# A change to a kernel

A Trainium2 kernel in raw Bass. Each change is traced through the code before it is run; then its result is given, and at the end why.

## The inputs

From the reference program:

~~~python
kernel_name = 'mk_flamingo_gated_d1_seqx_r8_543a25'
~~~

The reference program's inputs, by name, type and shape:

~~~text
x: float32 [128, 64, 128]
ctx_1024: float32 [128, 64, 128]
mask_BxSxS2_bk1: bool [128, 64, 64]
g_xattn: float32 [1]
g_ffn: float32 [1]
L0_xattn_Wq: float32 [128, 128]
L0_xattn_bq: float32 [128]
L0_xattn_Wk: float32 [128, 128]
L0_xattn_bk: float32 [128]
L0_xattn_Wv: float32 [128, 128]
L0_xattn_bv: float32 [128]
L0_ffn_gate_w: float32 [8, 128]
L0_ffn_w1: float32 [8, 128, 128]
L0_ffn_w2: float32 [8, 128, 128]
L0_ffn_w3: float32 [8, 128, 128]
L0_ffn_sw1: float32 [128, 128]
L0_ffn_sw2: float32 [128, 128]
L0_ffn_sw3: float32 [128, 128]
L0_ffn_expert_bias: float32 [8]
~~~

## The kernel

This version passes the check below.

~~~python
from contextlib import ExitStack
import numpy as np
import concourse.bass as bass
from concourse import mybir
F32 = mybir.dt.float32
F32R = mybir.dt.float32r
U8 = mybir.dt.uint8
ALU = mybir.AluOpType
ACT = mybir.ActivationFunctionType
X = mybir.AxisListType.X
P = 128
BATCHES, SEQ, DIM = 128, 64, 128
EXPERTS, TOP_K = 8, 2
TOKENS = BATCHES * SEQ
TILE = P
TILES = 4
GROUP = TILES * TILE
GROUPS = TOKENS // GROUP
PAIR = TILE // SEQ
HALVES = 2
PER_HALF = EXPERTS // HALVES
SHARED = EXPERTS
SHARED_COLS = 2 * DIM + EXPERTS
EPS = 1e-5
SCALE = float(np.float32(1.0) / np.sqrt(np.float32(DIM)))
MASKED = -1e9 / SCALE
W13 = 0
W2 = W13 + 2 * EXPERTS * DIM
WSH = W2 + EXPERTS * DIM
WSH2 = WSH + SHARED_COLS
WCOLS = WSH2 + DIM
class Queue:
    def __init__(self):
        self.steps = []
        self.seen = {}
    def wait(self, *marks):
        for sem, value in marks:
            if self.seen.get(id(sem), 0) < value:
                self.seen[id(sem)] = value
                self.steps.append(lambda eng, s=sem, v=value: eng.wait_ge(s.handle, v))
    def do(self, instruction):
        self.steps.append(instruction)
    def make(self, sem, instruction, by=1):
        sem.value += by
        self.steps.append(lambda eng: instruction(eng).then_inc(sem.handle, by))
        return (sem, sem.value)
    def play(self, eng):
        for step in self.steps:
            step(eng)
class Counter:
    def __init__(self, handle):
        self.handle = handle
        self.value = 0
class Slot:
    def __init__(self, ap):
        self.ap = ap
        self.readers = []
def build(nc, x, ctx_t, mask, w_qkv, b_qk, bv_row, bias_row, gates, w_moe, out):
    stack = ExitStack()
    with stack:
        def sb(name, shape, dt=F32):
            return stack.enter_context(nc.sbuf_tensor(name, shape, dt))
        def sem(name):
            return Counter(stack.enter_context(nc.semaphore(name)))
        def ring(name, n, shape, dt=F32):
            whole = sb(name, [P, n] + shape, dt)
            return [Slot(whole[:, i]) for i in range(n)]
        rows = sb("rows", [P, GROUPS * TILES, DIM])
        ctx_in = ring("ctx_in", 3, [GROUP])
        ctx_hi, ctx_lo = ring("ctx_hi", 2, [GROUP], F32R), ring("ctx_lo", 2, [GROUP], F32R)
        normed = ring("normed", 2, [TILES, DIM])
        nT_hi, nT_lo = ring("nT_hi", 2, [GROUP], F32R), ring("nT_lo", 2, [GROUP], F32R)
        qT, kT = ring("qT", 2, [GROUP]), ring("kT", 2, [GROUP])
        vals = ring("vals", 3, [TILES, DIM])
        scores = ring("scores", 2, [TILES, SEQ])
        probs = ring("probs", 2, [TILES, SEQ])
        diag = ring("diag", 2, [TILES, TILE])
        diagT = ring("diagT", 2, [TILES, TILE])
        y_sb = ring("y_sb", 1, [GROUP])
        act = ring("act", 3, [PER_HALF, DIM])
        hid = ring("hid", 4, [PER_HALF, DIM])
        raw = sb("raw", [P, WCOLS])
        w_hi, w_lo = sb("w_hi", [P, WCOLS], F32R), sb("w_lo", [P, WCOLS], F32R)
        hT_hi, hT_lo = sb("hT_hi", [P, EXPERTS + 2, GROUP], F32R), sb("hT_lo", [P, EXPERTS + 2, GROUP], F32R)
        qkv_raw = sb("qkv_raw", [P, 3 * DIM])
        qkv_hi, qkv_lo = sb("qkv_hi", [P, 3 * DIM], F32R), sb("qkv_lo", [P, 3 * DIM], F32R)
        bqk = sb("bqk", [P, 2])
        bv_all = sb("bv_all", [P, DIM])
        bias_all = sb("bias_all", [P, EXPERTS])
        gate_in, gate_t = sb("gate_in", [P, 2]), sb("gate_t", [P, 2])
        mask_sb = sb("mask_sb", [P, GROUPS * TILES, SEQ], U8)
        keep = sb("keep", [P, GROUPS * TILES, SEQ], U8)
        ident = sb("ident", [P, P])
        lower, upper = sb("lower", [P, TILES, EXPERTS, EXPERTS]), sb("upper", [P, TILES, EXPERTS, EXPERTS])
        own_half, gate_own = sb("own_half", [P, PAIR]), sb("gate_own", [P, PAIR])
        neg_half = sb("neg_half", [P, TILES])
        stats = ring("stats", 2, [TILES, 6])
        moments = ring("moments", 2, [TILES, 2])
        var_eps, rstd = ring("var_eps", 2, [TILES]), ring("rstd", 2, [TILES])
        row_max, row_sum, row_inv = ring("row_max", 2, [TILES]), ring("row_sum", 2, [TILES]), ring("row_inv", 2, [TILES])
        row_scale = ring("row_scale", 2, [TILES, PAIR])
        th = ring("th", 2, [TILES, EXPERTS])
        sig = ring("sig", 2, [TILES, EXPERTS])
        ranked = ring("ranked", 2, [TILES, EXPERTS])
        over, least = ring("over", 2, [TILES, EXPERTS, EXPERTS]), ring("least", 2, [TILES, EXPERTS, EXPERTS])
        rank, chosen = ring("rank", 2, [TILES, EXPERTS]), ring("chosen", 2, [TILES, EXPERTS])
        s1, s2 = ring("s1", 2, [TILES, EXPERTS]), ring("s2", 2, [TILES, EXPERTS])
        banks = [Slot(stack.enter_context(nc.psum_tensor(f"bank{i}", [P, GROUP], F32))[:, :]) for i in range(8)]
        x_in = [sem(f"x_in{g}") for g in range(GROUPS)]
        ctx_come = [sem(f"ctx_come{i}") for i in range(3)]
        small_in, mask_in, w_in, qkv_in, gates_in = (sem(n) for n in ("small_in", "mask_in", "w_in", "qkv_in", "gates_in"))
        ident_made, tri_made, half_made, own_made, fill_made = (
            sem(n) for n in ("ident_made", "tri_made", "half_made", "own_made", "fill_made"))
        keep_made, tanh_g, gate_own_made, qkv_split_hi, qkv_split_lo, w_split_hi, w_split_lo = (
            sem(n) for n in ("keep_made", "tanh_g", "gate_own_made", "qkv_split_hi", "qkv_split_lo", "w_split_hi", "w_split_lo"))
        stats_made, moments_made, eps_added, rstd_made, normed_made = (
            sem(n) for n in ("stats_made", "moments_made", "eps_added", "rstd_made", "normed_made"))
        ctx_hi_made, ctx_lo_made = sem("ctx_hi_made"), sem("ctx_lo_made")
        nT_done, nT_hi_made, nT_lo_made = sem("nT_done"), sem("nT_hi_made"), sem("nT_lo_made")
        k_done, v_done, q_done = sem("k_done"), sem("v_done"), sem("q_done")
        k_made, v_made, q_made = sem("k_made"), sem("v_made"), sem("q_made")
        scores_done, scores_made, max_made, shifted, exp_made = (
            sem(n) for n in ("scores_done", "scores_made", "max_made", "shifted", "exp_made"))
        sum_made, inv_made, scale_made, diag_made = (sem(n) for n in ("sum_made", "inv_made", "scale_made", "diag_made"))
        diagT_done, diagT_made, attn_done, rows_made = (
            sem(n) for n in ("diagT_done", "diagT_made", "attn_done", "rows_made"))
        up_done, gate_done, act_made, prod_made, hid_made = (
            sem(n) for n in ("up_done", "gate_done", "act_made", "prod_made", "hid_made"))
        sh_done, sh_act_made, th_made, sh_hid_made = (sem(n) for n in ("sh_done", "sh_act_made", "th_made", "sh_hid_made"))
        sig_made, ranked_made, over_made, least_made, tie_made, rank_made, chosen_made, s1_made, s2_made = (
            sem(n) for n in ("sig_made", "ranked_made", "over_made", "least_made", "tie_made", "rank_made",
                             "chosen_made", "s1_made", "s2_made"))
        hT_done, hT_hi_made, hT_lo_made = sem("hT_done"), sem("hT_hi_made"), sem("hT_lo_made")
        y_done, y_made, yT_done, result_made = sem("y_done"), sem("y_made"), sem("yT_done"), sem("result_made")
        stored = sem("stored")
        sp, pe, dve, act_q, pool = Queue(), Queue(), Queue(), Queue(), Queue()
        row_of = lambda g: rows[:, TILES * g:TILES * (g + 1), :]
        x_tiles = x.rearrange("(t p) d -> p t d", p=P)
        out_tiles = out.rearrange("(t p) d -> p t d", p=P)
        x_there, ctx_there = {}, {}
        def load_x(g):
            x_there[g] = sp.make(x_in[g], lambda e: e.dma_start(row_of(g), x_tiles[:, TILES * g:TILES * (g + 1), :]), 16)
        def load_ctx(g):
            slot = ctx_in[g % 3]
            sp.wait(*slot.readers)
            ctx_there[g] = sp.make(ctx_come[g % 3], lambda e: e.dma_start(slot.ap, ctx_t[:, g * GROUP:(g + 1) * GROUP]), 16)
        load_x(0)
        load_ctx(0)
        qkv_there = sp.make(qkv_in, lambda e: e.dma_start(qkv_raw[:, :], w_qkv), 16)
        sp.make(small_in, lambda e: e.dma_start(bqk[:, :], b_qk), 16)
        sp.make(small_in, lambda e: e.dma_start(bv_all[:, :], bv_row.to_broadcast([P, DIM])), 16)
        small_there = sp.make(small_in, lambda e: e.dma_start(bias_all[:, :], bias_row.to_broadcast([P, EXPERTS])), 16)
        gates_there = sp.make(gates_in, lambda e: e.dma_start(gate_in[:, :], gates.to_broadcast([P, 2])), 16)
        load_x(1)
        load_ctx(1)
        mask_there = sp.make(mask_in, lambda e: e.dma_start(mask_sb[:, :, :], mask), 16)
        w_there = sp.make(w_in, lambda e: e.dma_start(raw[:, :], w_moe), 16)
        zeroed = pool.make(ident_made, lambda e: e.memset(ident[:, :], 0.0))
        pool.wait(zeroed)
        ident_there = pool.make(ident_made, lambda e: e.affine_select(
            out=ident[:, :], in_=ident[:, :], compare_op=ALU.not_equal, fill=1.0, base=0, pattern=[[-1, P]],
            channel_multiplier=1))
        half_there = pool.make(half_made, lambda e: e.memset(neg_half[:, :], -0.5))
        half_ones = pool.make(own_made, lambda e: e.memset(own_half[:, :], 1.0))
        pool.wait(half_ones)
        for b, (base, step) in enumerate(((SEQ - 1, -1), (-SEQ, 1))):
            own_there = pool.make(own_made, lambda e, b=b, base=base, step=step: e.affine_select(
                out=own_half[:, b:b + 1], in_=own_half[:, b:b + 1], compare_op=ALU.is_ge, fill=0.0, base=base,
                pattern=[[0, 1]], channel_multiplier=step))
        tri_made_ones = [pool.make(tri_made, lambda e, t=t: e.memset(t[:, :, :, :], 1.0)) for t in (lower, upper)]
        pool.wait(*tri_made_ones)
        for t, sign in ((lower, 1), (upper, -1)):
            tri_there = pool.make(tri_made, lambda e, t=t, sign=sign: e.affine_select(
                out=t[:, :, :, :], in_=t[:, :, :, :], compare_op=ALU.is_gt, fill=0.0, base=0,
                pattern=[[0, TILES], [sign, EXPERTS], [-sign, EXPERTS]], channel_multiplier=0))
        act_q.wait(gates_there)
        tanh_there = act_q.make(tanh_g, lambda e: e.activation(gate_t[:, :], gate_in[:, :], ACT.Tanh))
        dve.wait(tanh_there, own_there)
        gate_own_there = dve.make(gate_own_made, lambda e: e.tensor_scalar(
            gate_own[:, :], own_half[:, :], gate_t[:, 0:1], None, ALU.mult))
        def split(hi_queue, lo_queue, there, src, hi, lo, hi_sem, lo_sem):
            hi_queue.wait(*there)
            if hi_queue is act_q:
                hi_there = hi_queue.make(hi_sem, lambda e: e.activation(hi, src, ACT.Copy))
            else:
                hi_there = hi_queue.make(hi_sem, lambda e: e.tensor_copy(hi, src))
            lo_queue.wait(hi_there)
            lo_there = lo_queue.make(lo_sem, lambda e: e.tensor_tensor(lo, src, hi.bitcast(F32), ALU.subtract))
            return hi_there, lo_there
        qkv_split = split(dve, dve, [qkv_there], qkv_raw[:, :], qkv_hi[:, :], qkv_lo[:, :], qkv_split_hi, qkv_split_lo)
        def passes(w_pair, m_pair, out_ap, first=True, last=True):
            order = ((w_pair[0], m_pair[0]), (w_pair[0], m_pair[1]), (w_pair[1], m_pair[0]))
            return [lambda e, w=w, m=m, a=(first and n == 0), b=(last and n == 2): e.matmul(out_ap, w, m, start=a, stop=b)
                    for n, (w, m) in enumerate(order)]
        def run(queue, instructions, sem_=None):
            for ins in instructions[:-1]:
                queue.do(ins)
            if sem_ is None:
                queue.do(instructions[-1])
                return None
            return queue.make(sem_, instructions[-1])
        rstd_there, moments_there, normed_there = {}, {}, {}
        def norm_stats(n, g, rows_there):
            st, mo, ve, rs = (r[n % 2] for r in (stats, moments, var_eps, rstd))
            dve.wait(*rows_there)
            src = row_of(g)
            for t in range(TILES):
                made = dve.make(stats_made, lambda e, t=t: e.bn_stats(st.ap[:, t, :], src[:, t, :]))
            dve.wait(made)
            dve.wait(*mo.readers)
            for t in range(TILES):
                moments_there[n] = dve.make(moments_made, lambda e, t=t: e.bn_aggr(mo.ap[:, t, :], st.ap[:, t, :]))
            pool.wait(moments_there[n], half_there)
            pool.wait(*rs.readers)
            eps_there = pool.make(eps_added, lambda e: e.tensor_scalar(ve.ap, mo.ap[:, :, 1], EPS, None, ALU.add))
            pool.wait(eps_there)
            rstd_there[n] = pool.make(rstd_made, lambda e: e.tensor_tensor(rs.ap, ve.ap, neg_half[:, :], ALU.pow))
        def norm_apply(n, g):
            dst, mo, rs = normed[n % 2], moments[n % 2], rstd[n % 2]
            dve.wait(rstd_there[n])
            dve.wait(*dst.readers)
            src = row_of(g)
            for t in range(TILES):
                normed_there[n] = dve.make(normed_made, lambda e, t=t: e.tensor_scalar(
                    dst.ap[:, t, :], src[:, t, :], mo.ap[:, t, 0:1], rs.ap[:, t:t + 1], ALU.subtract, ALU.mult))
            mo.readers = rs.readers = [normed_there[n]]
        nT_turned = {}
        def norm_turn(n, bank):
            src = normed[n % 2]
            pe.wait(normed_there[n], ident_there)
            pe.wait(*bank.readers)
            nT_turned[n] = run(pe, [lambda e, t=t: e.transpose(bank.ap[:, t * TILE:(t + 1) * TILE], src.ap[:, t, :], ident[:, :])
                                    for t in range(TILES)], nT_done)
            src.readers = [nT_turned[n]]
        nT_there = {}
        def norm_split(n, bank):
            hi, lo = nT_hi[n % 2], nT_lo[n % 2]
            act_q.wait(*hi.readers)
            dve.wait(*lo.readers)
            nT_there[n] = split(act_q, dve, [nT_turned[n]], bank.ap, hi.ap, lo.ap, nT_hi_made, nT_lo_made)
            bank.readers = [nT_there[n][1]]
        nT_bank, q_bank, k_bank, v_bank, s_bank, dT_bank, at_bank = banks[:7]
        ctx_split, q_there, k_there, v_there, exp_there = {}, {}, {}, {}, {}
        scale_there, diag_there, diagT_there, rows_there = {}, {}, {}, {}
        def split_ctx(g):
            hi, lo, src = ctx_hi[g % 2], ctx_lo[g % 2], ctx_in[g % 3]
            act_q.wait(*hi.readers)
            pool.wait(*lo.readers)
            ctx_split[g] = split(act_q, pool, [ctx_there[g]], src.ap, hi.ap, lo.ap, ctx_hi_made, ctx_lo_made)
            src.readers = [ctx_split[g][1]]
        def project_kv(g):
            hi, lo = ctx_hi[g % 2], ctx_lo[g % 2]
            pe.wait(*qkv_split, *ctx_split[g])
            pe.wait(*k_bank.readers)
            w = (qkv_hi[:, DIM:2 * DIM], qkv_lo[:, DIM:2 * DIM])
            k_ready = run(pe, passes(w, (hi.ap, lo.ap), k_bank.ap), k_done)
            pe.wait(*v_bank.readers)
            w = (qkv_hi[:, 2 * DIM:], qkv_lo[:, 2 * DIM:])
            steps = []
            for t in range(TILES):
                at = slice(t * TILE, (t + 1) * TILE)
                steps += passes((hi.ap[:, at], lo.ap[:, at]), w, v_bank.ap[:, t * DIM:(t + 1) * DIM])
            v_ready = run(pe, steps, v_done)
            hi.readers = lo.readers = [v_ready]
            k, v = kT[g % 2], vals[g % 3]
            act_q.wait(k_ready, small_there)
            act_q.wait(*k.readers)
            k_there[g] = act_q.make(k_made, lambda e: e.activation(k.ap, k_bank.ap, ACT.Identity, bias=bqk[:, 1:2]))
            k_bank.readers = [k_there[g]]
            dve.wait(v_ready, small_there)
            dve.wait(*v.readers)
            v_there[g] = dve.make(v_made, lambda e: e.tensor_tensor(
                v.ap, v_bank.ap.rearrange("p (t d) -> p t d", t=TILES),
                bv_all[:, :].unsqueeze(1).to_broadcast([P, TILES, DIM]), ALU.add))
            v_bank.readers = [v_there[g]]
        def project_q(g):
            hi, lo, q = nT_hi[g % 2], nT_lo[g % 2], qT[g % 2]
            pe.wait(*nT_there[g])
            pe.wait(*q_bank.readers)
            q_ready = run(pe, passes((qkv_hi[:, :DIM], qkv_lo[:, :DIM]), (hi.ap, lo.ap), q_bank.ap), q_done)
            hi.readers = lo.readers = [q_ready]
            act_q.wait(q_ready)
            act_q.wait(*q.readers)
            q_there[g] = act_q.make(q_made, lambda e: e.activation(q.ap, q_bank.ap, ACT.Identity, bias=bqk[:, 0:1]))
            q_bank.readers = [q_there[g]]
        max_there, scores_ready = {}, {}
        def make_scores(g):
            q, k = qT[g % 2], kT[g % 2]
            pe.wait(q_there[g], k_there[g])
            pe.wait(*s_bank.readers)
            steps = []
            for t in range(TILES):
                for b in range(PAIR):
                    at = slice(t * TILE + b * SEQ, t * TILE + (b + 1) * SEQ)
                    steps.append(lambda e, at=at, t=t, b=b: e.matmul(
                        s_bank.ap[b * SEQ:(b + 1) * SEQ, t * SEQ:(t + 1) * SEQ], q.ap[:, at], k.ap[:, at],
                        start=True, stop=True))
            scores_ready[g] = run(pe, steps, scores_done)
            q.readers = k.readers = [scores_ready[g]]
        def mask_scores(g):
            sc, mx = scores[g % 2], row_max[g % 2]
            kept = keep[:, TILES * g:TILES * (g + 1), :]
            pool.wait(*sc.readers)
            filled = pool.make(fill_made, lambda e: e.memset(sc.ap, MASKED))
            dve.wait(mask_there)
            keep_there = dve.make(keep_made, lambda e: e.tensor_scalar(
                kept, mask_sb[:, TILES * g:TILES * (g + 1), :], 0.0, None, ALU.is_equal))
            dve.wait(scores_ready[g], filled, keep_there)
            made = dve.make(scores_made, lambda e: e.copy_predicated(
                sc.ap, kept, s_bank.ap[:, :TILES * SEQ].rearrange("p (t k) -> p t k", t=TILES)))
            s_bank.readers = [made]
            dve.wait(made)
            dve.wait(*mx.readers)
            max_there[g] = dve.make(max_made, lambda e: e.reduce_max(mx.ap, sc.ap, X))
            pool.wait(max_there[g])
            off = pool.make(shifted, lambda e: e.tensor_tensor(
                sc.ap, sc.ap, mx.ap.unsqueeze(2).to_broadcast([P, TILES, SEQ]), ALU.subtract))
            mx.readers = [off]
            pr = probs[g % 2]
            act_q.wait(off)
            act_q.wait(*pr.readers)
            exp_there[g] = act_q.make(exp_made, lambda e: e.activation(pr.ap, sc.ap, ACT.Exp, scale=SCALE))
            sc.readers = [exp_there[g]]
        def normalise(g):
            pr, sm, iv, rs, dg = probs[g % 2], row_sum[g % 2], row_inv[g % 2], row_scale[g % 2], diag[g % 2]
            dve.wait(exp_there[g])
            dve.wait(*iv.readers)
            summed = dve.make(sum_made, lambda e: e.reduce_sum(sm.ap, pr.ap, X))
            dve.wait(summed)
            inverted = dve.make(inv_made, lambda e: e.reciprocal(iv.ap, sm.ap))
            dve.wait(inverted, gate_own_there)
            dve.wait(*rs.readers)
            full = [P, TILES, PAIR]
            scale_there[g] = dve.make(scale_made, lambda e: e.tensor_tensor(
                rs.ap, iv.ap.unsqueeze(2).to_broadcast(full), gate_own[:, :].unsqueeze(1).to_broadcast(full), ALU.mult))
            iv.readers = [scale_there[g]]
            pool.wait(scale_there[g])
            pool.wait(*dg.readers)
            full4 = [P, TILES, PAIR, SEQ]
            diag_there[g] = pool.make(diag_made, lambda e: e.tensor_tensor(
                dg.ap.rearrange("p t (b k) -> p t b k", b=PAIR), pr.ap.unsqueeze(2).to_broadcast(full4),
                rs.ap.unsqueeze(3).to_broadcast(full4), ALU.mult))
            pr.readers = rs.readers = [diag_there[g]]
        def turn_probs(g):
            dg, dt = diag[g % 2], diagT[g % 2]
            pe.wait(diag_there[g])
            pe.wait(*dT_bank.readers)
            turned = run(pe, [lambda e, t=t: e.transpose(dT_bank.ap[:, t * TILE:(t + 1) * TILE], dg.ap[:, t, :], ident[:, :])
                              for t in range(TILES)], diagT_done)
            dg.readers = [turned]
            act_q.wait(turned)
            act_q.wait(*dt.readers)
            diagT_there[g] = act_q.make(diagT_made, lambda e: e.activation(
                dt.ap, dT_bank.ap.rearrange("p (t c) -> p t c", t=TILES), ACT.Copy))
            dT_bank.readers = [diagT_there[g]]
        def attend(g):
            dt, v = diagT[g % 2], vals[g % 3]
            pe.wait(diagT_there[g], v_there[g])
            pe.wait(*at_bank.readers)
            attended = run(pe, [lambda e, t=t: e.matmul(at_bank.ap[:, t * DIM:(t + 1) * DIM], dt.ap[:, t, :], v.ap[:, t, :],
                                                        start=True, stop=True) for t in range(TILES)], attn_done)
            dt.readers = v.readers = [attended]
            dve.wait(attended, normed_there[g])
            rows_there[g] = dve.make(rows_made, lambda e: e.tensor_tensor(
                row_of(g), row_of(g), at_bank.ap.rearrange("p (t d) -> p t d", t=TILES), ALU.add))
            at_bank.readers = [rows_there[g]]
        w_split = {}
        def split_weights(c):
            at = slice(c * GROUP, min((c + 1) * GROUP, WCOLS))
            w_split[c] = split(act_q, pool, [w_there], raw[:, at], w_hi[:, at], w_lo[:, at], w_split_hi, w_split_lo)
        for s in range(GROUPS + 3):
            now, last, before, oldest = s, s - 1, s - 2, s - 3
            has = lambda g: 0 <= g < GROUPS
            if s + 2 < GROUPS:
                load_x(s + 2)
                load_ctx(s + 2)
            if has(now):
                norm_stats(now, now, [x_there[now]])
            if has(last):
                norm_turn(last, nT_bank)
                norm_split(last, nT_bank)
            if has(oldest):
                turn_probs(oldest)
            if has(before):
                make_scores(before)
                mask_scores(before)
            if has(now):
                norm_apply(now, now)
                split_ctx(now)
            if has(last):
                project_kv(last)
            if has(before):
                normalise(before)
            if has(last):
                project_q(last)
            if has(oldest):
                attend(oldest)
            if 1 <= s and (s - 1) * GROUP < WCOLS:
                split_weights(s - 1)
        up_banks, gate_banks, hT_banks, y_bank, side_bank = banks[0:2], banks[2:4], banks[4:6], banks[6], banks[7]
        all_weights = [m for pair in w_split.values() for m in pair]
        units = 0
        th_there, sh_act_there, s1_there, s2_there, sh_hid_there = {}, {}, {}, {}, {}
        hid_count = 0
        def shared_layer1(g, pair):
            nonlocal units
            n = GROUPS + g
            hi, lo = nT_hi[n % 2], nT_lo[n % 2]
            u = units
            units += 1
            pe.wait(*nT_there[n], *all_weights)
            ac, hd = act[act_turn(g, pair)], sh_hid[g % 2]
            for i in range(2):
                t = 2 * pair + i
                bank = (up_banks, gate_banks)[i][u % 2]
                at = slice(t * TILE, (t + 1) * TILE)
                out_ap = bank.ap[:, :SHARED_COLS]
                pe.wait(*bank.readers)
                w = slice(WSH, WSH + SHARED_COLS)
                ready = run(pe, passes((hi.ap[:, at], lo.ap[:, at]), (w_hi[:, w], w_lo[:, w]), out_ap), sh_done)
                act_q.wait(ready)
                act_q.wait(*ac.readers)
                if t == 0:
                    act_q.wait(*th[g % 2].readers)
                th_there[g] = act_q.make(th_made, lambda e, bank=bank, t=t: e.activation(
                    th[g % 2].ap[:, t, :], bank.ap[:, 2 * DIM:SHARED_COLS], ACT.Tanh, scale=0.5))
                silu = act_q.make(sh_act_made, lambda e, bank=bank, i=i: e.activation(
                    ac.ap[:, i, :], bank.ap[:, :DIM], ACT.Silu))
                dve.wait(silu)
                if t == 0:
                    dve.wait(*hd.readers)
                sh_hid_there[g] = dve.make(sh_hid_made, lambda e, bank=bank, i=i, t=t: e.tensor_tensor(
                    hd.ap[:, t, :], ac.ap[:, i, :], bank.ap[:, DIM:2 * DIM], ALU.mult))
                bank.readers = [sh_hid_there[g]]
            ac.readers = [sh_hid_there[g]]
        turns = 0
        def act_turn(*_):
            nonlocal turns
            turns += 1
            return (turns - 1) % 3
        sh_hid = ring("sh_hid", 2, [TILES, DIM])
        def route(g):
            i = g % 2
            dve.wait(th_there[g])
            dve.wait(*sig[i].readers)
            a = dve.make(sig_made, lambda e: e.tensor_scalar(sig[i].ap, th[i].ap, 0.5, 0.5, ALU.mult, ALU.add))
            th[i].readers = [a]
            dve.wait(a, small_there)
            b = dve.make(ranked_made, lambda e: e.tensor_tensor(
                ranked[i].ap, sig[i].ap, bias_all[:, :].unsqueeze(1).to_broadcast([P, TILES, EXPERTS]), ALU.add))
            dve.wait(b)
            full = [P, TILES, EXPERTS, EXPERTS]
            other, own = ranked[i].ap.unsqueeze(2).to_broadcast(full), ranked[i].ap.unsqueeze(3).to_broadcast(full)
            dve.wait(*over[i].readers)
            c = dve.make(over_made, lambda e: e.tensor_tensor(over[i].ap, other, own, ALU.is_gt))
            d = dve.make(least_made, lambda e: e.tensor_tensor(least[i].ap, other, own, ALU.is_ge))
            pool.wait(c, d, tri_there)
            f = pool.make(tie_made, lambda e: e.tensor_tensor(over[i].ap, over[i].ap, upper[:, :, :, :], ALU.mult))
            h = pool.make(tie_made, lambda e: e.tensor_tensor(least[i].ap, least[i].ap, lower[:, :, :, :], ALU.mult))
            pool.wait(f, h)
            k = pool.make(tie_made, lambda e: e.tensor_tensor(over[i].ap, over[i].ap, least[i].ap, ALU.add))
            dve.wait(k)
            r = dve.make(rank_made, lambda e: e.reduce_sum(rank[i].ap, over[i].ap, X))
            over[i].readers = [r]
            dve.wait(r)
            ch = dve.make(chosen_made, lambda e: e.tensor_scalar(chosen[i].ap, rank[i].ap, float(TOP_K), None, ALU.is_lt))
            dve.wait(ch)
            dve.wait(*s1[i].readers)
            s1_there[g] = dve.make(s1_made, lambda e: e.tensor_tensor(s1[i].ap, chosen[i].ap, sig[i].ap, ALU.mult))
            sig[i].readers = [s1_there[g]]
            dve.wait(s1_there[g])
            dve.wait(*s2[i].readers)
            s2_there[g] = dve.make(s2_made, lambda e: e.tensor_tensor(s2[i].ap, s1[i].ap, s1[i].ap, ALU.mult))
        hid_there = {}
        def layer1(g, u):
            nonlocal units, hid_count
            t, half = u // HALVES, u % HALVES
            n = GROUPS + g
            hi, lo = nT_hi[n % 2], nT_lo[n % 2]
            at = slice(t * TILE, (t + 1) * TILE)
            up, gt = up_banks[units % 2], gate_banks[units % 2]
            units += 1
            pe.wait(*nT_there[n], *all_weights)
            ready = []
            for m, (bank, made) in enumerate(((up, up_done), (gt, gate_done))):
                c = W13 + (half * 2 + m) * PER_HALF * DIM
                w = slice(c, c + PER_HALF * DIM)
                pe.wait(*bank.readers)
                ready.append(run(pe, passes((hi.ap[:, at], lo.ap[:, at]), (w_hi[:, w], w_lo[:, w]), bank.ap), made))
            if u == TILES * HALVES - 1:
                hi.readers = lo.readers = [ready[1]]
            ac, hd = act[act_turn()], hid[hid_count % 4]
            hid_count += 1
            act_q.wait(ready[0], s1_there[g])
            act_q.wait(*ac.readers)
            for j in range(PER_HALF):
                e_ = half * PER_HALF + j
                silu = act_q.make(act_made, lambda e, j=j, e_=e_: e.activation(
                    ac.ap[:, j, :], up.ap[:, j * DIM:(j + 1) * DIM], ACT.Silu, scale=s1[g % 2].ap[:, t, e_:e_ + 1]))
            up.readers = [silu]
            s1[g % 2].readers = [silu]
            dve.wait(silu, ready[1])
            dve.wait(*hd.readers)
            prod = dve.make(prod_made, lambda e: e.tensor_tensor(
                hd.ap, ac.ap, gt.ap.rearrange("p (j d) -> p j d", j=PER_HALF), ALU.mult))
            ac.readers = gt.readers = [prod]
            pool.wait(prod, s2_there[g])
            es = slice(half * PER_HALF, (half + 1) * PER_HALF)
            hid_there[g, u] = pool.make(hid_made, lambda e: e.tensor_tensor(
                hd.ap, hd.ap, s2[g % 2].ap[:, t, es].unsqueeze(2).to_broadcast([P, PER_HALF, DIM]), ALU.mult))
            s2[g % 2].readers = [hid_there[g, u]]
            waiting.append((hd, hid_there[g, u], slice(half * PER_HALF, (half + 1) * PER_HALF), at, g))
        waiting, turned_count = [], 0
        hT_there = {}
        y_ready = {}
        def turn_hidden():
            nonlocal turned_count
            hd, there, slots, at, g = waiting.pop(0)
            bank = hT_banks[turned_count % 2]
            turned_count += 1
            pe.wait(there)
            pe.wait(*bank.readers)
            turned = run(pe, [lambda e, j=j: e.transpose(bank.ap[:, j * TILE:(j + 1) * TILE], hd.ap[:, j, :], ident[:, :])
                              for j in range(4)], hT_done)
            hd.readers = [turned]
            if at is None:
                hi, lo, src = hT_hi[:, slots, :], hT_lo[:, slots, :], bank.ap
                free = y_ready.get(g - 2)
            else:
                hi, lo, src = hT_hi[:, slots, at], hT_lo[:, slots, at], bank.ap.rearrange("p (j c) -> p j c", j=PER_HALF)
                free = y_ready.get(g - 1)
            if free:
                act_q.wait(free)
                dve.wait(free)
            pair = split(act_q, dve, [turned], src, hi, lo, hT_hi_made, hT_lo_made)
            bank.readers = [pair[1]]
            hT_there[g] = pair
        yT_there = {}
        def layer2(g):
            pe.wait(*hT_there[g])
            pe.wait(*y_bank.readers)
            steps = []
            order = [SHARED] + list(range(EXPERTS))
            for k, e_ in enumerate(order):
                c = WSH2 if e_ == SHARED else W2 + e_ * DIM
                slot = SHARED + g % 2 if e_ == SHARED else e_
                w = slice(c, c + DIM)
                steps += passes((w_hi[:, w], w_lo[:, w]), (hT_hi[:, slot, :], hT_lo[:, slot, :]), y_bank.ap,
                                first=(k == 0), last=(k == len(order) - 1))
            y_ready[g] = run(pe, steps, y_done)
            act_q.wait(y_ready[g], tanh_there)
            act_q.wait(*y_sb[0].readers)
            yT_there[g] = act_q.make(y_made, lambda e: e.activation(y_sb[0].ap, y_bank.ap, ACT.Copy, scale=gate_t[:, 1:2]))
            y_bank.readers = [yT_there[g]]
        def finish(g):
            pe.wait(yT_there[g])
            pe.wait(*side_bank.readers)
            turned = run(pe, [lambda e, t=t: e.transpose(side_bank.ap[:, t * DIM:(t + 1) * DIM],
                                                         y_sb[0].ap[:, t * TILE:(t + 1) * TILE], ident[:, :])
                              for t in range(TILES)], yT_done)
            y_sb[0].readers = [turned]
            dve.wait(turned, normed_there[GROUPS + g])
            made = dve.make(result_made, lambda e: e.tensor_tensor(
                row_of(g), row_of(g), side_bank.ap.rearrange("p (t d) -> p t d", t=TILES), ALU.add))
            side_bank.readers = [made]
            sp.wait(made)
            return sp.make(stored, lambda e: e.dma_start(out_tiles[:, TILES * g:TILES * (g + 1), :], row_of(g)), 16)
        def prepare(g, part):
            if g >= GROUPS:
                return
            n = GROUPS + g
            if part == 0:
                norm_stats(n, g, [rows_there[g]])
            elif part == 1:
                norm_apply(n, g)
            elif part == 2:
                norm_turn(n, side_bank)
                norm_split(n, side_bank)
            elif part == 3:
                shared_layer1(g, 0)
            elif part == 4:
                shared_layer1(g, 1)
                route(g)
                waiting.append((sh_hid[g % 2], sh_hid_there[g], SHARED + g % 2, None, g))
        for part in range(5):
            prepare(0, part)
        for g in range(GROUPS):
            for u in range(TILES * HALVES):
                layer1(g, u)
                if u == 2 and g:
                    layer2(g - 1)
                if u == 3 and g:
                    finish(g - 1)
                if u >= 1:
                    prepare(g + 1, u - 1)
                while len(waiting) > 2:
                    turn_hidden()
        while waiting:
            turn_hidden()
        layer2(GROUPS - 1)
        all_stored = finish(GROUPS - 1)
        sp.wait(all_stored)
        block = stack.enter_context(nc.Block())
        block.sync(sp.play)
        block.tensor(pe.play)
        block.vector(dve.play)
        block.scalar(act_q.play)
        block.gpsimd(pool.play)
def kernel(**inputs):
    import concourse.bacc as bacc
    from concourse.bass_utils import run_bass_kernel_spmd
    a = {k: np.asarray(v) for k, v in inputs.items()}
    down = lambda w: w.transpose(2, 0, 1)
    w1, w3 = (down(a[f"L0_ffn_w{i}"]).reshape(DIM, HALVES, PER_HALF * DIM) for i in (1, 3))
    w13 = np.stack([w1, w3], axis=2).reshape(DIM, -1)
    w_moe = np.concatenate([w13, down(a["L0_ffn_w2"]).reshape(DIM, -1), a["L0_ffn_sw1"].T, a["L0_ffn_sw3"].T,
                            a["L0_ffn_gate_w"].T, a["L0_ffn_sw2"].T], axis=1)
    arrays = {
        "x": a["x"].reshape(TOKENS, DIM),
        "ctx_t": a["ctx_1024"].reshape(TOKENS, DIM).T,
        "mask": a["mask_BxSxS2_bk1"].reshape(TOKENS // TILE, TILE, SEQ).transpose(1, 0, 2),
        "w_qkv": np.concatenate([a[f"L0_xattn_W{n}"].T for n in "qkv"], axis=1),
        "b_qk": np.stack([a["L0_xattn_bq"], a["L0_xattn_bk"]], axis=1),
        "bv_row": a["L0_xattn_bv"].reshape(1, DIM),
        "bias_row": a["L0_ffn_expert_bias"].reshape(1, EXPERTS),
        "gates": np.stack([a["g_xattn"], a["g_ffn"]], axis=1),
        "w_moe": w_moe,
    }
    arrays = {k: np.ascontiguousarray(v) for k, v in arrays.items()}
    nc = bacc.Bacc("TRN2", target_bir_lowering=False, num_devices=1)
    aps = [nc.dram_tensor(k, v.shape, mybir.dt.from_np(v.dtype), kind="ExternalInput").ap() for k, v in arrays.items()]
    out = nc.dram_tensor("out", (TOKENS, DIM), F32, kind="ExternalOutput").ap()
    build(nc, *aps, out)
    r = run_bass_kernel_spmd(nc, [arrays], core_ids=[0])
    return r.results[0]["out"].reshape(BATCHES, SEQ, DIM)
~~~

## The check

Each version is built for the chip and then run in the instruction-level simulator with its race detector on. The run must end, and the outputs must be finite and agree with the reference within bounds. A version can fail by a data race, a semaphore race, a deadlock, NaN or inf, wrong values, a read of memory that it has not written, or a refusal by the build. The simulator fills memory that was never written with NaN and refuses most reads of bytes that still belong to an earlier tile.

## Change 1, to the kernel above

~~~diff
--- before.py
+++ after.py
@@ -58,38 +58,24 @@
 def build(nc, x, ctx_t, mask, w_qkv, b_qk, bv_row, bias_row, gates, w_moe, out):
     stack = ExitStack()
     with stack:
-        def sb(name, shape, dt=F32):
-            return stack.enter_context(nc.sbuf_tensor(name, shape, dt))
+        def sb(name, shape, dt=F32, scope=stack):
+            return scope.enter_context(nc.sbuf_tensor(name, shape, dt))
         def sem(name):
             return Counter(stack.enter_context(nc.semaphore(name)))
-        def ring(name, n, shape, dt=F32):
-            whole = sb(name, [P, n] + shape, dt)
+        def ring(name, n, shape, dt=F32, scope=stack):
+            whole = sb(name, [P, n] + shape, dt, scope)
             return [Slot(whole[:, i]) for i in range(n)]
         rows = sb("rows", [P, GROUPS * TILES, DIM])
-        ctx_in = ring("ctx_in", 3, [GROUP])
-        ctx_hi, ctx_lo = ring("ctx_hi", 2, [GROUP], F32R), ring("ctx_lo", 2, [GROUP], F32R)
         normed = ring("normed", 2, [TILES, DIM])
         nT_hi, nT_lo = ring("nT_hi", 2, [GROUP], F32R), ring("nT_lo", 2, [GROUP], F32R)
-        qT, kT = ring("qT", 2, [GROUP]), ring("kT", 2, [GROUP])
-        vals = ring("vals", 3, [TILES, DIM])
-        scores = ring("scores", 2, [TILES, SEQ])
-        probs = ring("probs", 2, [TILES, SEQ])
-        diag = ring("diag", 2, [TILES, TILE])
-        diagT = ring("diagT", 2, [TILES, TILE])
         y_sb = ring("y_sb", 1, [GROUP])
         act = ring("act", 3, [PER_HALF, DIM])
         hid = ring("hid", 4, [PER_HALF, DIM])
-        raw = sb("raw", [P, WCOLS])
         w_hi, w_lo = sb("w_hi", [P, WCOLS], F32R), sb("w_lo", [P, WCOLS], F32R)
-        hT_hi, hT_lo = sb("hT_hi", [P, EXPERTS + 2, GROUP], F32R), sb("hT_lo", [P, EXPERTS + 2, GROUP], F32R)
-        qkv_raw = sb("qkv_raw", [P, 3 * DIM])
-        qkv_hi, qkv_lo = sb("qkv_hi", [P, 3 * DIM], F32R), sb("qkv_lo", [P, 3 * DIM], F32R)
         bqk = sb("bqk", [P, 2])
         bv_all = sb("bv_all", [P, DIM])
         bias_all = sb("bias_all", [P, EXPERTS])
         gate_in, gate_t = sb("gate_in", [P, 2]), sb("gate_t", [P, 2])
-        mask_sb = sb("mask_sb", [P, GROUPS * TILES, SEQ], U8)
-        keep = sb("keep", [P, GROUPS * TILES, SEQ], U8)
         ident = sb("ident", [P, P])
         lower, upper = sb("lower", [P, TILES, EXPERTS, EXPERTS]), sb("upper", [P, TILES, EXPERTS, EXPERTS])
         own_half, gate_own = sb("own_half", [P, PAIR]), sb("gate_own", [P, PAIR])
@@ -105,6 +91,23 @@
         over, least = ring("over", 2, [TILES, EXPERTS, EXPERTS]), ring("least", 2, [TILES, EXPERTS, EXPERTS])
         rank, chosen = ring("rank", 2, [TILES, EXPERTS]), ring("chosen", 2, [TILES, EXPERTS])
         s1, s2 = ring("s1", 2, [TILES, EXPERTS]), ring("s2", 2, [TILES, EXPERTS])
+        sh_hid = ring("sh_hid", 2, [TILES, DIM])
+        attention = stack.enter_context(ExitStack())
+        ctx_in = ring("ctx_in", 3, [GROUP], scope=attention)
+        ctx_hi, ctx_lo = ring("ctx_hi", 2, [GROUP], F32R, scope=attention), ring("ctx_lo", 2, [GROUP], F32R, scope=attention)
+        qT, kT = ring("qT", 2, [GROUP], scope=attention), ring("kT", 2, [GROUP], scope=attention)
+        vals = ring("vals", 3, [TILES, DIM], scope=attention)
+        scores = ring("scores", 2, [TILES, SEQ], scope=attention)
+        probs = ring("probs", 2, [TILES, SEQ], scope=attention)
+        diag = ring("diag", 2, [TILES, TILE], scope=attention)
+        diagT = ring("diagT", 2, [TILES, TILE], scope=attention)
+        raw = sb("raw", [P, WCOLS], scope=attention)
+        qkv_raw = sb("qkv_raw", [P, 3 * DIM], scope=attention)
+        qkv_hi, qkv_lo = sb("qkv_hi", [P, 3 * DIM], F32R, scope=attention), sb("qkv_lo", [P, 3 * DIM], F32R, scope=attention)
+        mask_sb = sb("mask_sb", [P, GROUPS * TILES, SEQ], U8, scope=attention)
+        keep = sb("keep", [P, GROUPS * TILES, SEQ], U8, scope=attention)
+        attention.close()
+        hT_hi, hT_lo = ring("hT_hi", 2, [EXPERTS + 1, GROUP], F32R), ring("hT_lo", 2, [EXPERTS + 1, GROUP], F32R)
         banks = [Slot(stack.enter_context(nc.psum_tensor(f"bank{i}", [P, GROUP], F32))[:, :]) for i in range(8)]
         x_in = [sem(f"x_in{g}") for g in range(GROUPS)]
         ctx_come = [sem(f"ctx_come{i}") for i in range(3)]
@@ -199,13 +202,27 @@
                 queue.do(instructions[-1])
                 return None
             return queue.make(sem_, instructions[-1])
+        chores = []
+        def finish_chore(chore):
+            for _ in chore:
+                pass
+        def drip():
+            if chores:
+                try:
+                    next(chores[0])
+                except StopIteration:
+                    chores.pop(0)
+                    drip()
         rstd_there, moments_there, normed_there = {}, {}, {}
         def norm_stats(n, g, rows_there):
             st, mo, ve, rs = (r[n % 2] for r in (stats, moments, var_eps, rstd))
             dve.wait(*rows_there)
             src = row_of(g)
             for t in range(TILES):
+                if t == 2:
+                    yield
                 made = dve.make(stats_made, lambda e, t=t: e.bn_stats(st.ap[:, t, :], src[:, t, :]))
+            yield
             dve.wait(made)
             dve.wait(*mo.readers)
             for t in range(TILES):
@@ -215,15 +232,19 @@
             eps_there = pool.make(eps_added, lambda e: e.tensor_scalar(ve.ap, mo.ap[:, :, 1], EPS, None, ALU.add))
             pool.wait(eps_there)
             rstd_there[n] = pool.make(rstd_made, lambda e: e.tensor_tensor(rs.ap, ve.ap, neg_half[:, :], ALU.pow))
+            yield
         def norm_apply(n, g):
             dst, mo, rs = normed[n % 2], moments[n % 2], rstd[n % 2]
             dve.wait(rstd_there[n])
             dve.wait(*dst.readers)
             src = row_of(g)
             for t in range(TILES):
+                if t == 2:
+                    yield
                 normed_there[n] = dve.make(normed_made, lambda e, t=t: e.tensor_scalar(
                     dst.ap[:, t, :], src[:, t, :], mo.ap[:, t, 0:1], rs.ap[:, t:t + 1], ALU.subtract, ALU.mult))
             mo.readers = rs.readers = [normed_there[n]]
+            yield
         nT_turned = {}
         def norm_turn(n, bank):
             src = normed[n % 2]
@@ -375,7 +396,7 @@
                 load_x(s + 2)
                 load_ctx(s + 2)
             if has(now):
-                norm_stats(now, now, [x_there[now]])
+                finish_chore(norm_stats(now, now, [x_there[now]]))
             if has(last):
                 norm_turn(last, nT_bank)
                 norm_split(last, nT_bank)
@@ -385,7 +406,7 @@
                 make_scores(before)
                 mask_scores(before)
             if has(now):
-                norm_apply(now, now)
+                finish_chore(norm_apply(now, now))
                 split_ctx(now)
             if has(last):
                 project_kv(last)
@@ -400,6 +421,8 @@
         up_banks, gate_banks, hT_banks, y_bank, side_bank = banks[0:2], banks[2:4], banks[4:6], banks[6], banks[7]
         all_weights = [m for pair in w_split.values() for m in pair]
         units = 0
+        attention_over = [q_there[GROUPS - 1], scores_ready[GROUPS - 1], exp_there[GROUPS - 1], diag_there[GROUPS - 1],
+                          diagT_there[GROUPS - 1], rows_there[GROUPS - 1]] + all_weights
         th_there, sh_act_there, s1_there, s2_there, sh_hid_there = {}, {}, {}, {}, {}
         hid_count = 0
         def shared_layer1(g, pair):
@@ -438,39 +461,47 @@
             nonlocal turns
             turns += 1
             return (turns - 1) % 3
-        sh_hid = ring("sh_hid", 2, [TILES, DIM])
         def route(g):
             i = g % 2
             dve.wait(th_there[g])
             dve.wait(*sig[i].readers)
             a = dve.make(sig_made, lambda e: e.tensor_scalar(sig[i].ap, th[i].ap, 0.5, 0.5, ALU.mult, ALU.add))
             th[i].readers = [a]
+            yield
             dve.wait(a, small_there)
             b = dve.make(ranked_made, lambda e: e.tensor_tensor(
                 ranked[i].ap, sig[i].ap, bias_all[:, :].unsqueeze(1).to_broadcast([P, TILES, EXPERTS]), ALU.add))
+            yield
             dve.wait(b)
             full = [P, TILES, EXPERTS, EXPERTS]
             other, own = ranked[i].ap.unsqueeze(2).to_broadcast(full), ranked[i].ap.unsqueeze(3).to_broadcast(full)
             dve.wait(*over[i].readers)
             c = dve.make(over_made, lambda e: e.tensor_tensor(over[i].ap, other, own, ALU.is_gt))
             d = dve.make(least_made, lambda e: e.tensor_tensor(least[i].ap, other, own, ALU.is_ge))
+            yield
             pool.wait(c, d, tri_there)
             f = pool.make(tie_made, lambda e: e.tensor_tensor(over[i].ap, over[i].ap, upper[:, :, :, :], ALU.mult))
             h = pool.make(tie_made, lambda e: e.tensor_tensor(least[i].ap, least[i].ap, lower[:, :, :, :], ALU.mult))
             pool.wait(f, h)
             k = pool.make(tie_made, lambda e: e.tensor_tensor(over[i].ap, over[i].ap, least[i].ap, ALU.add))
+            yield
+            yield
             dve.wait(k)
             r = dve.make(rank_made, lambda e: e.reduce_sum(rank[i].ap, over[i].ap, X))
             over[i].readers = [r]
+            yield
             dve.wait(r)
             ch = dve.make(chosen_made, lambda e: e.tensor_scalar(chosen[i].ap, rank[i].ap, float(TOP_K), None, ALU.is_lt))
+            yield
             dve.wait(ch)
             dve.wait(*s1[i].readers)
             s1_there[g] = dve.make(s1_made, lambda e: e.tensor_tensor(s1[i].ap, chosen[i].ap, sig[i].ap, ALU.mult))
             sig[i].readers = [s1_there[g]]
+            yield
             dve.wait(s1_there[g])
             dve.wait(*s2[i].readers)
             s2_there[g] = dve.make(s2_made, lambda e: e.tensor_tensor(s2[i].ap, s1[i].ap, s1[i].ap, ALU.mult))
+            yield
         hid_there = {}
         def layer1(g, u):
             nonlocal units, hid_count
@@ -504,6 +535,7 @@
             prod = dve.make(prod_made, lambda e: e.tensor_tensor(
                 hd.ap, ac.ap, gt.ap.rearrange("p (j d) -> p j d", j=PER_HALF), ALU.mult))
             ac.readers = gt.readers = [prod]
+            drip()
             pool.wait(prod, s2_there[g])
             es = slice(half * PER_HALF, (half + 1) * PER_HALF)
             hid_there[g, u] = pool.make(hid_made, lambda e: e.tensor_tensor(
@@ -523,32 +555,36 @@
             turned = run(pe, [lambda e, j=j: e.transpose(bank.ap[:, j * TILE:(j + 1) * TILE], hd.ap[:, j, :], ident[:, :])
                               for j in range(4)], hT_done)
             hd.readers = [turned]
+            hi, lo, src = hT_hi[g % 2], hT_lo[g % 2], bank.ap
             if at is None:
-                hi, lo, src = hT_hi[:, slots, :], hT_lo[:, slots, :], bank.ap
-                free = y_ready.get(g - 2)
+                hi_ap, lo_ap = hi.ap[:, slots, :], lo.ap[:, slots, :]
             else:
-                hi, lo, src = hT_hi[:, slots, at], hT_lo[:, slots, at], bank.ap.rearrange("p (j c) -> p j c", j=PER_HALF)
-                free = y_ready.get(g - 1)
-            if free:
-                act_q.wait(free)
-                dve.wait(free)
-            pair = split(act_q, dve, [turned], src, hi, lo, hT_hi_made, hT_lo_made)
+                hi_ap, lo_ap, src = hi.ap[:, slots, at], lo.ap[:, slots, at], src.rearrange("p (j c) -> p j c", j=PER_HALF)
+            act_q.wait(*attention_over, *hi.readers)
+            dve.wait(*attention_over, *lo.readers)
+            pair = split(act_q, dve, [turned], src, hi_ap, lo_ap, hT_hi_made, hT_lo_made)
             bank.readers = [pair[1]]
-            hT_there[g] = pair
+            hT_there.setdefault(g, []).append(pair)
+            drip()
         yT_there = {}
-        def layer2(g):
-            pe.wait(*hT_there[g])
-            pe.wait(*y_bank.readers)
+        def layer2(g, piece):
+            order = ([SHARED] + list(range(EXPERTS)))[2 * piece:2 * piece + 2]
+            if piece == 0:
+                pe.wait(*y_bank.readers)
+            hi, lo = hT_hi[g % 2], hT_lo[g % 2]
             steps = []
-            order = [SHARED] + list(range(EXPERTS))
-            for k, e_ in enumerate(order):
+            for e_ in order:
+                needed = hT_there[g][-1 if e_ != SHARED and e_ >= PER_HALF else -2]
+                pe.wait(*needed)
                 c = WSH2 if e_ == SHARED else W2 + e_ * DIM
-                slot = SHARED + g % 2 if e_ == SHARED else e_
                 w = slice(c, c + DIM)
-                steps += passes((w_hi[:, w], w_lo[:, w]), (hT_hi[:, slot, :], hT_lo[:, slot, :]), y_bank.ap,
-                                first=(k == 0), last=(k == len(order) - 1))
-            y_ready[g] = run(pe, steps, y_done)
-            act_q.wait(y_ready[g], tanh_there)
+                steps = passes((w_hi[:, w], w_lo[:, w]), (hi.ap[:, e_, :], lo.ap[:, e_, :]), y_bank.ap,
+                               first=(e_ == SHARED), last=(e_ == EXPERTS - 1))
+                done = run(pe, steps, y_done)
+            if order[-1] != EXPERTS - 1:
+                return
+            hi.readers = lo.readers = [done]
+            act_q.wait(done, tanh_there)
             act_q.wait(*y_sb[0].readers)
             yT_there[g] = act_q.make(y_made, lambda e: e.activation(y_sb[0].ap, y_bank.ap, ACT.Copy, scale=gate_t[:, 1:2]))
             y_bank.readers = [yT_there[g]]
@@ -570,34 +606,45 @@
                 return
             n = GROUPS + g
             if part == 0:
-                norm_stats(n, g, [rows_there[g]])
+                chores.append(norm_stats(n, g, [rows_there[g]]))
+                chores.append(norm_apply(n, g))
             elif part == 1:
-                norm_apply(n, g)
-            elif part == 2:
                 norm_turn(n, side_bank)
                 norm_split(n, side_bank)
+            elif part == 2:
+                shared_layer1(g, 0)
             elif part == 3:
-                shared_layer1(g, 0)
-            elif part == 4:
                 shared_layer1(g, 1)
-                route(g)
-                waiting.append((sh_hid[g % 2], sh_hid_there[g], SHARED + g % 2, None, g))
-        for part in range(5):
+                chores.append(route(g))
+                waiting.append((sh_hid[g % 2], sh_hid_there[g], SHARED, None, g))
+        def drain_chores():
+            while chores:
+                finish_chore(chores.pop(0))
+        for part in range(4):
             prepare(0, part)
+            drain_chores()
+        PREPARE_AT = {0: 0, 2: 1, 3: 2, 4: 3}
+        LAYER2_AT = {1: [0], 2: [1], 3: [2], 4: [3], 5: [4]}
+        FINISH_AT = 6
         for g in range(GROUPS):
             for u in range(TILES * HALVES):
                 layer1(g, u)
-                if u == 2 and g:
-                    layer2(g - 1)
-                if u == 3 and g:
-                    finish(g - 1)
-                if u >= 1:
-                    prepare(g + 1, u - 1)
+                if g:
+                    for piece in LAYER2_AT.get(u, []):
+                        layer2(g - 1, piece)
+                    if u == FINISH_AT:
+                        finish(g - 1)
+                if u in PREPARE_AT:
+                    if PREPARE_AT[u]:
+                        drain_chores()
+                    prepare(g + 1, PREPARE_AT[u])
                 while len(waiting) > 2:
                     turn_hidden()
+            drain_chores()
         while waiting:
             turn_hidden()
-        layer2(GROUPS - 1)
+        for piece in range(5):
+            layer2(GROUPS - 1, piece)
         all_stored = finish(GROUPS - 1)
         sp.wait(all_stored)
         block = stack.enter_context(nc.Block())
~~~

### Trace

1. The diff by hunk.
 - `sb`/`ring` gain `scope`.
 - Attention buffers move into an `ExitStack` named `attention`, closed before `hT_hi, hT_lo` are allocated; these become rings of 2 with `[EXPERTS + 1, GROUP]`. `sh_hid` moves up.
 - `chores`, `finish_chore`, `drip` appear; `norm_stats`, `norm_apply`, `route` become generators.
 - `attention_over` lists marks of the last group plus all weight splits.
 - `layer1` and `turn_hidden` call `drip()`; `turn_hidden` waits `attention_over` and the slot's readers.
 - `layer2` is cut in five pieces; `prepare` has four parts; the main loop has a new schedule.

2. Space, per partition. Persistent: rows 64·128·4 = 32768; normed 4096; nT 8192; y_sb 2048; act 6144; hid 8192. WCOLS = 2048+1024+264+128 = 3464, so w_hi and w_lo take 27712. ident 512; lower and upper 2048; bv_all 512; sh_hid 4096; over and least 4096; the small rings are about 2 KiB. Sum about 102.5 KB. Attention: ctx_in 6144, ctx_hi/lo 8192, qT/kT 8192, vals 6144, scores 2048, probs 2048, diag 4096, diagT 4096, raw 13856, qkv_raw 1536, qkv_hi/lo 3072, masks 8192: 67616. hT: 2·2·9·512·4 = 73728. The larger tail gives about 176 KB, well under the 208 KiB that the Trainium skill's SBUF page calls usable. Before, the same sum held attention plus 81920 of hT, about 250 KB against about 208 KiB; yet that version passes. Correction of that sum: persistent without sh_hid is about 98 KB, +67.6 KB + 40960 (hT_hi and hT_lo are 10·512·4 = 20480 each, not doubled) = about 207 KB. It fits, which explains the change.

3. Does the hT ring overlay attention memory safely? hT_hi covers the first 36864 bytes of the freed region, hT_lo the next 36864; the region is 67616 bytes long, so every attention buffer is under it, with about 6 KB of fresh space past the end. The first writer is `turn_hidden`, on ACT (hi) and DVE (lo), both after `*attention_over`. Test each buffer's last accesses:
 - ctx_in: DMA write, then reads by ACT and Pool in `split_ctx`. The lo mark is `ctx_split[15][1]`; PE waits both before K, and scores wait k_there. `scores_ready[15]` follows transitively.
 - ctx_hi/lo: PE reads K and V. V's matmuls are before `scores_ready[15]` on PE, and the Trainium skill's TensorE page says matmuls complete in program order.
 - qT: written by ACT (`q_there[15]`), read before `scores_ready`. kT: likewise through k_there.
 - vals: written by DVE, read in attend, covered by `rows_there[15]`, whose DVE add waits `attended`.
 - scores: `exp_there[15]` is the last reader; Pool's shift is before it.
 - probs: reduce_sum on DVE and Pool's diag read; `diag_there[15]` waits scale_there, which follows the sum.
 - diag: PE transposes, before `diagT_there`. diagT: `attended`, before rows_there.
 - raw: read by ACT and Pool, `all_weights` holds both marks of every chunk. WCOLS/512 gives 7 chunks, s=1..7.
 - qkv_raw: read by DVE; PE waited qkv_split. qkv_hi/lo: last PE read is Q of group 15, before q_there.
 - mask_sb and keep: `keep_there` and copy_predicated precede max, shift, exp of group 15.
 Earlier groups: each engine's marks are cumulative counters of one producing engine, so the value for 15 includes all earlier increments. Even-slot users are therefore covered. Split marks share `w_split_hi` on ACT alone and `w_split_lo` on Pool alone. This overlay closes.

4. Are the marks in `Queue.wait` deduplicated properly? `seen` is per semaphore and monotone, so a repeated `attention_over` costs nothing. DMA-written buffers are covered through the readers' waits. ctx DMA of group 15 was waited by ACT and Pool.

5. Does anything still write attention names after the closing phase? Phase two uses normed, nT, act, hid, th, sh_hid; none was freed. stats, moments and rstd are persistent.

6. Generators in phase one: `finish_chore(norm_stats(...))` runs whole, so the sequence equals the former one. `norm_apply` reads `rstd_there[n]` only when started. The closures: `lambda e, t=t` binds st, mo, src per call frame. Fine.

7. `prepare(0, part)` for parts 0 to 3 with `drain_chores` after each. Part 0: stats and apply run. Part 1: turn uses `normed_there[16]`, present. Part 2 and 3: shared layer, then route drained, setting s1_there[0], s2_there[0]. `layer1(0,0)` finds them. The shared item is put in waiting with slots = SHARED = 8.

8. Main loop g=0. u=0: `layer1` appends hid(0,0); its `drip` finds no chores. Then prepare(1,0) queues stats and apply; waiting = [shared0, h0], length 2. u=1: drip runs stats t=0,1; waiting 3, turn shared0, drip runs stats t=2,3. u=2: drip makes aggr and Pool's rstd; PREPARE_AT[2]=1, so chores drain (apply completes), then norm_turn(17). One turn: h0, drip empty. u=3: shared pair 0; u=4: shared pair 1, route(1) queued, shared1 appended to waiting; waiting is then [h2,h3,h4,sh1] less what is turned. At u=4 the list was [h2,h3] and becomes [h2,h3,h4,sh1]; two turns (h2,h3), each dripping route. u=5,6,7 drip twice each; drain at the end. Route has 9 yields and its first drip at u=4; the rest is drained by u=7.

9. Is the generator's `drip` inside `layer1` hazardous? It sits after `prod` and before Pool's hid; it may place norm_stats, norm_apply or route for g+1. Route reads th[i], i=(g+1)%2, written by ACT. `th` slot reuse waits th readers `a`. If `a` were not yet queued when the next writer comes (`prepare(g+3, 2)`), readers would be stale; but route(g+1) is drained by the end of group g. `ranked` has no readers list: `b` of g+1 writes slot (g+1)%2, whose readers c, d of g-1 are on DVE earlier. DVE is strict FIFO and `r` waited on Pool's k that waited c and d, with `dve.wait(k)` earlier. `rank` and `chosen` are DVE-only with waits between. `least[i]`: its last reader is Pool's h and k; r waits k; `over[i].readers=[r]`. Closed.

10. s1 slot reuse: `s1_there[g+1]` writes slot (g+1)%2, waiting `s1[i].readers` = last silu of group g-1, queued whole a group earlier. s2 likewise waits hid_there[g-1,7]. sig: `readers=[s1_there]`. `s1[g%2].readers=[silu]` during group g concerns the other slot. Good.

11. norm_stats slot order: aggr waits mo.readers from n-2's apply. `st` of n is written over st of n-2, read by aggr of n-2 on DVE; norm_apply waited rstd, which waited moments. Fine. `ve` is Pool only, with eps of n-2 read by pow; rs.readers (n-2's apply) waited on that pow. Fine.

12. Waiting order and hT_there. For g the turns run: sh(g) first, then h(0)...h(7)? In step 8 sh1 is appended after h4 of group 0, so group 1's list of pairs begins with sh1, then h(1,0)...h(1,7). hT_there[1] is [sh, h0..h7]; -1 is h7 (t=3, half 1), -2 is h6 (t=3, half 0). Those counters are cumulative on ACT and on DVE, so h6's mark covers half 0 and the shared slot, h7's mark covers half 1. Correct if both are turned before layer2 reads the list.

13. Timing of that list. At the end of group 0's u=7 waiting holds 2. The trail: after u=4, [h4,sh1]; u=5 adds h5, turns h4; u=6 adds h6, turns sh1; u=7 adds h7, turns h5: [h6,h7]. Group 1: u=0 adds h0, turns h6: [h7,h0]. u=1: `layer1(1,1)` adds h1, making [h7,h0,h1]; then layer2(0,0) runs before the `while`. So h7 of group 0 is not turned when piece 0 (shared, e0) is built. hT_there[0] then is [sh0,h0..h6], eight pairs. For SHARED and e0 the index is -2, which gives h5, not h6. Is this the fault? h5 is half 1 of t=2, and e0 needs h6 (half 0, t=3).

14. Follow it. u=1, piece 0: waits h5's pair. SHARED slot data for t=0..3: turned earlier, fine. e0: reads `hi.ap[:, 0, :]`, all 512 columns, including t=3 columns written by h6's split. h6's turn was issued at u=0 on PE; its split marks are one above h5's on hT_hi_made and hT_lo_made. Does anything else on PE order h6's split before e0's matmul? PE's steps after h6's transpose: layer1(1,1) matmuls, waiting up and gate bank readers: `silu` on ACT and prod on DVE of units two back. Unit counting: each group has 8 layer1 units and 2 shared units. The banks for layer1(1,1) were last used by layer1(0,7), the unit before (1,0). Its silu and prod were queued before h6's split at u=0's end. So those bank waits do not cover h6's split. `nT_there` is for group 1, older. h6's bank readers are waited only at the next use of that hT bank, two turns later. In u=1 no turn precedes layer2.

15. Check the `while` placement again: `while len(waiting) > 2: turn_hidden()` comes after the `if g:` block, so at u=1 the turn of h7 is after piece 0. At u=2, piece 1 (e1, e2) has hT_there[0] complete with nine; -2 is h6, -1 is h7, right. Only piece 0's e0 is affected. For g-1 = 0 the sequence of waiting needs a recheck: at u=0 group 0, [sh0,h0]; u=1 turns sh0 → [h0,h1]; u=2 turns h0 → [h1,h2]; u=3 turns h1 → [h2,h3]; u=4 adds h4, sh1, turns h2,h3 → [h4,sh1]; u=5 → [sh1,h5]; u=6 → [h5,h6]; u=7 → [h6,h7]; group 1 u=0 turns h6 → [h7,h0]. This confirms it: at u=1, h6 is last and h5 second last.

16. Does the race really lack an order? PE runs h6's transposes, then layer1(1,1)'s 24 instructions of 512 columns, then shared's 3, then e0. h6's split on ACT and DVE takes about a microsecond, likely long done, but in a happens-before sense e0's first matmul waits only the h5 marks. ACT executes h6's hi-split, then silus of (1,1) afterwards; PE never waits for those before e0. y_bank.readers for g=1 is empty; for later groups it is yT_there of g-2, older. So hT slot 0 columns 384..511 are read by PE with no wait on their writes. The values would normally be right, but the race detector is on.

17. Remaining places. hi.readers = [done] of layer2(g-1), set at u=5; slot reuse by group g+1's sh turned at u=6 of group g, after it. For sh(g+1) the slot is (g+1)%2, the same as g-1's, and its readers are set at u=5: fine. Final pieces after the `while` have all nine. `drip` inside `turn_hidden` only queues DVE and Pool work. Pool's and DVE's waits point at earlier-queued work, so no cycle is seen.

18. Weighing. The overlay, the space and the chores close. What remains is `needed = hT_there[g][-1 if ... else -2]` evaluated at u=1 before h7's turn: e0 waits h5's marks while h6's split is unordered with the read. The forecast is a data race on hT_hi/hT_lo slot 0, first met in group 1.

Verdict before the run: it fails with a data race (chance of passing: 8 in 100).

### Result

The version failed with a data race.

~~~text
RaceCondition: Single-core race (core 0)
WRITE(hT_hi) without proper synchronization with prior op READ(hT_hi) which is PE instruction #740, but this WRITE is only synchronized with PE instructions through #730.
Prior Instruction I-1133 :  PE Matmult out=[dt.float32@bank6_set:[[512, 128], [1, 512]]] in=[dt.float32r@hT_hi_set:[[9216, 128], [1, 512]], dt.float32r@w_hi_set+2048:[[3464, 128], [1, 128]]] start_tensor_calc=False stop_tensor_calc=False tile_size=(128, 128) tile_position=(0, 0) 
Current Instruction I-6325 : ACT Activation wait:S[hT_done]>=9 out=[dt.float32r@hT_hi_set+384:[[9216, 128], [512, 4], [1, 128]]] in=[dt.float32@bank4_set:[[512, 128], [1, 512]], 0, 1, 0] func=ActivationFunctionType.Copy  update:S[hT_hi_made]++1
~~~

## Trying a fix

Steps 13 to 16 found it. `S[hT_done]>=9` is h6's turn, and its ACT write at `hT_hi_set+384` covers slots 0 to 3; PE #740 is an e0 matmul (`w_hi_set+2048`, bank6) reading 512 columns. `-2` names h5's pair because h7 is still unturned. A fixed index must name h6.

~~~diff
--- before.py
+++ after.py
@@ -575,5 +575,5 @@
             steps = []
             for e_ in order:
-                needed = hT_there[g][-1 if e_ != SHARED and e_ >= PER_HALF else -2]
+                needed = hT_there[g][TILES * HALVES if e_ != SHARED and e_ >= PER_HALF else TILES * HALVES - 1]
                 pe.wait(*needed)
                 c = WSH2 if e_ == SHARED else W2 + e_ * DIM
~~~

With the shared pair at index 0, h6 sits at index 7 and h7 at index 8. Piece 0 is built with eight entries and needs only index 7; the first use of index 8 comes at piece 2, after h7's turn. Both splits are queued before the PE needs them and do not wait for that piece, so no cycle appears. Slot reuse at unit 6 follows the reader mark set at unit 5. A fault in the overlay hidden so far remains the main risk. Chance of passing: 89 in 100.

The patched version passed the check.

The run confirms that naming h6 at index 7 and h7 at index 8 closes the race in the simulator; the patched version was not run on a chip. It cures the fault and keeps the five pieces and the early schedule. One wait is wider than needed: the shared matmuls need only the pair at index 0 but now wait for h6's split too. The indices rely on turn order, shared pair first.

## Why change 1 failed

The deciding rule is in the code: PE's read must be ordered after the split that writes what it reads, and a wait on the pair before it in the list does not order that write. Before the change `layer2` ran at u == 2, after h7's turn, and waited for the group's newest pair. A chip could be harmed too: the Trainium skill's architecture page calls unsynced concurrent access a real hazard, so e0 can read unsplit bytes.

The trace in hindsight. The forecast before the first run was right. Steps 13 to 15 decided it. Step 16 has false parts: "24 instructions" is 6 (two banks of three passes; 730 + 6 + 3 + 1 = 740). "y_bank.readers for g=1 is empty" is false: `y_bank` and `at_bank` are both `banks[6]`, whose readers are `[rows_there[15]]`, which still do not order h6. "likely long done" was a guess, and "normally be right" rests on it; the message reports the read before the write. Step 2's "about 207 KB" leaves out `sh_hid`, which the passing kernel also allocates: about 211352 bytes, still under about 212,800. Step 4's "waited by ACT and Pool" is not exact: in `split` only ACT waits for the ctx DMA, and Pool waits for ACT's hi mark, which still orders its read. The patched version's pass settles the overlay of step 3 for the simulator.

To carry over. When a consumer is split into pieces that are queued earlier, check any index from the end of a list of completion marks against the list's content at the moment each piece is built, and confirm that the marks waited for cover the write of every column read; a later mark of the same cumulative counter covers the earlier ones, an earlier mark does not cover a later write.
